# A change to a kernel

A Trainium2 kernel in raw Bass. Each change is traced through the code before it is run; then its result is given, and at the end why.

## The inputs

From the reference program:

~~~python
kernel_name = 'mk_prb_d1_jaxref_r4_7d77a6'
~~~

The reference program's inputs, by name, type and shape:

~~~text
L0_attn_queries: float32 [4, 1024, 256]
L0_attn_Wq: float32 [256, 1024]
L0_attn_Wkv: float32 [256, 2048]
L0_attn_Wout: float32 [1024, 256]
L0_attn_bout: float32 [256]
L0_ffn_w_gate: float32 [704, 256]
L0_ffn_w_up: float32 [704, 256]
L0_ffn_w_down: float32 [256, 704]
~~~

## The kernel

This version passes the check below. Parts that the changes do not touch are left out, as marked.

~~~python
from contextlib import ExitStack
import numpy as np
import concourse.bass as bass
from concourse import mybir
F32 = mybir.dt.float32
F32R = mybir.dt.float32r
I32 = mybir.dt.int32
ALU = mybir.AluOpType
ACT = mybir.ActivationFunctionType
AX = mybir.AxisListType
P = 128
BATCH, SEQ, D = 4, 1024, 256
HEADS, DH, ROT = 16, 64, 32
INNER = HEADS * DH
FF = 704
BLOCK16 = 16
TOK = BATCH * SEQ
TILES = TOK // P
DC = D // P
FT = -(-FF // P)
FPAD = FT * P
FH = FF // 2
PAIRS = INNER // P
STEPS = BATCH * PAIRS
QT = SEQ // P
WP = 3 * P
GRP = 4
GCOL = GRP * P
SCALE = DH ** -0.5
EPS = 1e-5
EXPONENT = 0x7F800000
ROUND_AT = 1.5 * 2.0 ** 22
TIE_DOWN = 1.0 + 2.0 ** -21
HI, LO = 0, 1
PARTS = ((HI, HI), (LO, HI), (HI, LO))
class Chain:
    def __init__(self, eng, sem):
        self.eng, self.sem, self.base, self.n = eng, sem, 0, 0
    def turn(self, base):
        self.base, self.n = base, 0
# ... lines 41 to 43 left out
    def wait(self):
        self.eng.wait_ge(self.sem, self.base + self.n)
    def link(self, ins, beside=None):
# ... lines 47 to 50 left out
def blocks(ap):
    return ap.rearrange("p (n c) -> p n c", c=BLOCK16)
def spread(ap):
    return ap.unsqueeze(2).to_broadcast([P, ap.shape[1], BLOCK16])
# ... lines 55 to 83 left out
SCALE_OPS = 4
X_OPS = SCALE_OPS + 2
H_OPS = SCALE_OPS + 3
def weights_part(nc, sb, psum, sem, io, kept):
# ... lines 88 to 105 left out
    turned, high_out, low_out = sem("w_turned"), sem("w_high_out"), sem("w_low_out")
# ... lines 107 to 119 left out
    with nc.Block() as block:
        @block.sync
        def _(sp):
            full = FF // P
            for w, name in enumerate(("w_gate", "w_up")):
                rows = w_in[:, w, :].rearrange("p (t k) -> p t k", k=D)
                sp.dma_start(rows[:, 0:full, :],
                             io[name][0:full * P, :].rearrange("(t p) k -> p t k", p=P)).then_inc(w_ff_in[w], 16)
                sp.dma_start(rows[0:FF - full * P, full, :], io[name][full * P:FF, :]).then_inc(w_ff_in[w], 16)
            sp.dma_start(wd_in[:, :].rearrange("p (o k) -> p o k", o=DC)[:, :, 0:FF],
                         io["w_down"].rearrange("(o p) k -> p o k", p=P)).then_inc(w_ff_in[2], 16)
            sp.dma_start(ident[:, :], io["tables"][:, 0:P]).then_inc(tables_in, 16)
            sp.dma_start(x_all[:, :].rearrange("p (t d) -> p t d", d=D),
                         io["x"].rearrange("(t p) d -> p t d", p=P)).then_inc(x_in, 16)
            sp.dma_start(kept["bout"][:, :].rearrange("p (t d) -> p t d", d=D)[:, 0, :],
                         io["bout"].partition_broadcast(P)).then_inc(tables_in, 16)
            sp.dma_start(kept["rope"][:, :], io["tables"][:, P:]).then_inc(tables_in, 16)
            sp.dma_start(wo_in[:, :].rearrange("p (c n) -> p c n", c=PAIRS),
                         io["Wout"].rearrange("(c p) n -> p c n", p=P)).then_inc(wo_loaded, 16)
            for pr in range(PAIRS):
                u = pr % 2
                if pr >= 2:
                    sp.wait_ge(wp_low, pr - 1)
                sp.dma_start(wp_in[:, u, :], io["w_pairs"][pr]).then_inc(wp_loaded[u], 16)
                if pr >= 1:
                    sp.wait_ge(wp_low, pr)
                    sp.dma_start(io["wp_scratch"][pr - 1], wp_hl[:, 1 - u, :, :].bitcast(F32)).then_inc(wp_stored[1 - u], 16)
            sp.wait_ge(wp_low, PAIRS)
            sp.dma_start(io["wp_scratch"][PAIRS - 1], wp_hl[:, 1, :, :].bitcast(F32)).then_inc(wp_stored[1], 16)
            for u in range(2):
                sp.wait_ge(wp_stored[u], 16 * PAIRS // 2)
            sp.wait_ge(tables_in, 48)
        @block.gpsimd
        def _(pool):
            used, full = FF % P, FF // P
            nc.gpsimd.memset(w_in[used:P, :, full * D:FT * D], 0.0).then_inc(pads, 1)
            pool.wait_ge(pads, 1)
            nc.gpsimd.memset(wd_in[:, :].rearrange("p (o k) -> p o k", o=DC)[:, :, FF:FPAD], 0.0).then_inc(pads, 1)
            for pr in range(PAIRS):
                u = pr % 2
                pool.wait_ge(wp_high, pr + 1)
                nc.gpsimd.tensor_tensor(wp_hl[:, u, LO, :], wp_in[:, u, :], wp_hl[:, u, HI, :].bitcast(F32),
                                        ALU.subtract).then_inc(wp_low, 1)
            pool.wait_ge(wo_high, 1)
            nc.gpsimd.tensor_tensor(wo[:, LO, :], wo_in[:, :], wo[:, HI, :].bitcast(F32), ALU.subtract)
        @block.vector
        def _(dve):
            chain = Chain(dve, chain_s)
            def low_parts(n):
                dve.wait_ge(high_out, n + 1)
                for src, dst in outputs(n, *units[n]):
                    last = nc.vector.tensor_tensor(dst[LO], src, dst[HI].bitcast(F32), ALU.subtract)
                last.then_inc(low_out, 1)
            def statistics(k):
                if k == 0:
                    dve.wait_ge(x_in, 16)
                for t in range(GRP * k, GRP * (k + 1)):
                    nc.vector.bn_stats(stats[:, t, :], x_all[:, t * D:(t + 1) * D]).then_inc(stats_done, 1)
            dve.wait_ge(pads, 2)
            beside = [lambda k=k: statistics(k) for k in range(TILES // GRP)]
            for w in range(2):
                dve.wait_ge(w_ff_in[w], 32)
                block_scales(nc, chain, w_in[:, w, :], tmp)
                round_blocks(nc, chain, w_in[:, w, :], wq8[:, w, :], tmp).then_inc(quantised, 1)
                if w == 1:
                    low_parts(0)
                    low_parts(1)
            dve.wait_ge(w_ff_in[2], 16)
            block_scales(nc, chain, wd_in[:, :], tmp, beside[0:4])
            low_parts(2)
            low_parts(3)
            round_blocks(nc, chain, wd_in[:, :], wd8[:, :], tmp, beside[4:8]).then_inc(quantised, 1)
            dve.wait_ge(tables_in, 48)
            for t in range(1, GRP):
                nc.vector.tensor_copy(kept["bout"][:, t * D:(t + 1) * D], kept["bout"][:, 0:D])
            dve.wait_ge(stats_done, TILES)
            v = nc.vector
            even, odd = stats[:, :, 1], stats[:, :, 4]
            total, diff, spread, var, root = (a[:, :] for a in ln)
            chain.link(v.tensor_tensor(total, even, odd, ALU.add))
            chain.link(v.tensor_scalar(mean[:, :], total, 0.5, None, ALU.mult))
            chain.link(v.tensor_tensor(diff, even, odd, ALU.subtract))
            chain.link(v.tensor_tensor(spread, stats[:, :, 2], stats[:, :, 5], ALU.add))
            chain.link(v.scalar_tensor_tensor(out=diff, in0=diff, scalar=0.25, in1=diff, op0=ALU.mult, op1=ALU.mult))
            chain.link(v.scalar_tensor_tensor(out=var, in0=spread, scalar=1.0 / D, in1=diff, op0=ALU.mult, op1=ALU.add))
            v.tensor_scalar(var, var, EPS, None, ALU.add).then_inc(var_ready, 1)
            dve.wait_ge(sd_ready, 1)
            chain.link(v.reciprocal(root, root))
            chain.link(v.tensor_tensor(total, root, root, ALU.mult))
            chain.link(v.scalar_tensor_tensor(out=total, in0=total, scalar=-0.5, in1=var, op0=ALU.mult, op1=ALU.mult))
            chain.link(v.scalar_tensor_tensor(out=rstd[:, :], in0=total, scalar=1.5, in1=root, op0=ALU.add, op1=ALU.mult))
            for n in range(4, len(units)):
                low_parts(n)
        @block.scalar
        def _(act):
            def high_parts(n):
                act.wait_ge(turned, n + 1)
                for src, dst in outputs(n, *units[n]):
                    last = nc.scalar.activation(dst[HI], src, ACT.Copy)
                last.then_inc(high_out, 1)
            def high_pair(pr):
                u = pr % 2
                act.wait_ge(wp_loaded[u], 16 * (pr // 2 + 1))
                if pr >= 2:
                    act.wait_ge(wp_stored[u], 16 * (pr // 2))
                nc.scalar.activation(wp_hl[:, u, HI, :], wp_in[:, u, :], ACT.Copy).then_inc(wp_high, 1)
            for pairs, tiles in (((0, 1), (0, 1)), ((2, 3), (2, 3)), ((4, 5, 6, 7), ())):
                for pr in pairs:
                    high_pair(pr)
                for n in tiles:
                    high_parts(n)
            act.wait_ge(wo_loaded, 16)
            nc.scalar.activation(wo[:, HI, :], wo_in[:, :], ACT.Copy).then_inc(wo_high, 1)
            for n in range(4, len(units)):
                high_parts(n)
            act.wait_ge(var_ready, 1)
            nc.scalar.activation(ln[4][:, :], ln[3][:, :], ACT.Sqrt).then_inc(sd_ready, 1)
        @block.tensor
        def _(pe):
            pe.wait_ge(tables_in, 48)
            for n, (kind, w, c) in enumerate(units):
                pe.wait_ge(quantised, w + 1 if kind == "gu" else 3)
                if n >= 2:
                    pe.wait_ge(low_out, n - 1)
                dst = ps[n % 2]
                if kind == "gu":
                    for t in range(FT):
                        last = nc.tensor.transpose(dst[:, t * P:(t + 1) * P],
                                                   wq8[:, w, t * D + c * P:t * D + (c + 1) * P], ident[:, :])
                else:
                    for j in range(c, min(c + 4, FT)):
                        for o in range(DC):
                            at = (j - c) * D + o * P
                            last = nc.tensor.transpose(dst[:, at:at + P],
                                                       wd8[:, o * FPAD + j * P:o * FPAD + (j + 1) * P], ident[:, :])
                last.then_inc(turned, 1)
def ffn_part(nc, sb, psum, sem, io, kept):
    NG = TILES // GRP
# ... lines 258 to 297 left out
    def ahead(g, k):
        return type(g) is not int or g + k < NG
    def h_tmp(t):
        return tmp[0], scales[:, t % 2, :], *tmp[2:]
    def x_parts(t):
        for to, c0 in ((xnT, 0), (xqT, 2 * P)):
            yield to[:, t], x_ps[:, c0:c0 + 2 * P].rearrange("p (c n) -> p c n", c=DC)
    with nc.Block() as block:
        @block.vector
        def _(dve):
# ... lines 308 to 337 left out
            def low_h(n):
                dve.wait_ge(h_high, n + 1)
                nc.vector.tensor_tensor(hT[:, LO, :, :], turn[:, 0:FPAD].rearrange("p (c n) -> p c n", c=FT),
                                        hT[:, HI, :, :].bitcast(F32), ALU.subtract).then_inc(h_low, 1)
            def add_rest(g, u, t):
                dve.wait_ge(down_done, g * GRP + t + 1)
                dve.wait_ge(bias_added, g + 1)
                if not (type(g) is int and g * GRP + t < 2):
                    dve.wait_ge(res_stored[t % 2], 16 * (g * 2 + t // 2))
                nc.vector.tensor_tensor(res[:, t % 2, :], down_ps[:, 0:D], xb[:, u, t * D:(t + 1) * D],
                                        ALU.add).then_inc(res_ready, 1)
            def group(g, u):
                chain.turn(first_ops + g * GRP * H_OPS)
                for t in range(GRP):
                    n = g * GRP + t
                    early = type(n) is int and n < 2
                    later = []
                    if t == 0 and ahead(g, 2):
# ... lines 356 to 366 left out
                    if not early:
                        low_h(n - 2)
                    if not (type(n) is int and n == 0):
                        dve.wait_ge(hq_ready, n)
                    scaled, masked, bounded, summed, _, _ = round_steps(nc.vector, nc.vector, h[:, :], hq[:, 0:FF], h_tmp(t))
# ... lines 372 to 400 left out
        def _(pool):
            chain = Chain(pool, pool_chain)
            def x_steps_of(g, u):
                scaled, _, _, added, rounded, last = round_steps(nc.gpsimd, nc.vector, xn[:, u, :], xq[:, u, :], xtmp)
                def scale():
                    pool.wait_ge(x_steps, X_OPS * (g - 1) + SCALE_OPS)
                    scaled().then_inc(y_ready, 1)
                def add_and_subtract():
                    chain.turn((g - 1) * 2)
                    pool.wait_ge(x_steps, X_OPS * g)
                    chain.link(added())
                    chain.link(rounded())
                return scale, add_and_subtract, lambda: last().then_inc(group_ready, 1)
            def round_h(n, t):
                *_, rounded, last = round_steps(nc.gpsimd, nc.vector, h[:, :], hq[:, 0:FF], h_tmp(t))
                pool.wait_ge(h_summed, n + 1)
                rounded().then_inc(h_rounded, 1)
                if not (type(n) is int and n == 0):
                    pool.wait_ge(h_turned, n)
                pool.wait_ge(h_rounded, n + 1)
                last().then_inc(hq_ready, 1)
            def bias(g, u):
                nc.gpsimd.tensor_tensor(xb[:, u, :], x_all[:, bass.ds(g * GRP * D, GRP * D)], kept["bout"][:, :],
                                        ALU.add).then_inc(bias_added, 1)
            def group(g, u):
                x_work = x_steps_of(g + 2, u) if ahead(g, 2) else (None,) * 3
                for t in range(GRP):
                    if t == GRP - 1 and ahead(g, 1) and not (type(g) is int and g == 0):
                        pool.wait_ge(res_ready, g * GRP)
                    if t and x_work[t - 1]:
                        x_work[t - 1]()
                    if t == GRP - 1 and ahead(g, 1):
                        bias(g + 1, 1 - u)
                    round_h(g * GRP + t, t)
            for work in x_steps_of(1, 1):
                work()
            bias(0, 0)
            groups(pool, group)
        @block.scalar
        def _(act):
            def high_x(n, t):
                act.wait_ge(x_turned, n + 1)
                if t == 0 and not (type(n) is int and n == 0):
                    act.wait_ge(xn_stored, 4 * n)
                for to, src in x_parts(t):
                    ins = nc.scalar.activation(to[:, HI], src, ACT.Copy)
                ins.then_inc(x_high, 1)
            def high_h(n):
                act.wait_ge(h_turned, n + 1)
                if not (type(n) is int and n == 0):
                    act.wait_ge(down_done, n)
                nc.scalar.activation(hT[:, HI, :, :], turn[:, 0:FPAD].rearrange("p (c n) -> p c n", c=FT),
                                     ACT.Copy).then_inc(h_high, 1)
            def silu(n):
                act.wait_ge(gate_up, n + 1)
                if not (type(n) is int and n == 0):
                    act.wait_ge(h_done, n)
                nc.scalar.activation(sg[:, :].rearrange("p (a n) -> p a n", a=2), gate_ps[:, :, 0:FH],
                                     ACT.Silu).then_inc(silu_done, 1)
            def group(g, u):
                for t in range(GRP):
                    n = g * GRP + t
                    if t + 1 < GRP or ahead(g, 1):
                        silu(n + 1)
                    if ahead(g, 1):
                        high_x(n + GRP, t)
                    if not (type(n) is int and n == 0):
                        high_h(n - 1)
            for t in range(GRP):
                high_x(t, t)
            silu(0)
            groups(act, group)
            high_h(TILES - 1)
        @block.tensor
        def _(pe):
            def turn_x(n, u, t):
                if not (type(n) is int and n == 0):
                    pe.wait_ge(x_low, n)
                for i, src in enumerate((xn, xq)):
                    for c in range(DC):
                        ins = nc.tensor.transpose(x_ps[:, (DC * i + c) * P:(DC * i + c + 1) * P],
                                                  src[:, u, t * D + c * P:t * D + (c + 1) * P], ident[:, :])
                ins.then_inc(x_turned, 1)
            def gate_and_up(n, t):
                pe.wait_ge(x_low, n + 1)
                for w, ps in enumerate((gate_ps, up_ps)):
                    if not (type(n) is int and n == 0):
                        pe.wait_ge(h_done if w else silu_done, n)
                    for a in range(2):
                        k = 0
                        for xs, ws in PARTS:
                            for c in range(DC):
                                ins = nc.tensor.matmul(ps[:, a, 0:FH], xqT[:, t, xs, c, :],
                                                       wgT[:, ws, c, w, a * FH:(a + 1) * FH],
                                                       start=k == 0, stop=k == 3 * DC - 1)
                                k += 1
                ins.then_inc(gate_up, 1)
            def turn_h(n):
                pe.wait_ge(hq_ready, n + 1)
                for j in range(FT):
                    ins = nc.tensor.transpose(turn[:, j * P:(j + 1) * P], hq[:, j * P:(j + 1) * P], ident[:, :])
                ins.then_inc(h_turned, 1)
            def down(n):
                pe.wait_ge(h_low, n + 1)
                if not (type(n) is int and n == 0):
                    pe.wait_ge(res_ready, n)
                k = 0
                for hs, ws in PARTS:
                    for j in range(FT):
                        ins = nc.tensor.matmul(down_ps[:, 0:D], hT[:, hs, j, :], wdT[:, ws, j * D:(j + 1) * D],
                                               start=k == 0, stop=k == 3 * FT - 1)
                        k += 1
                ins.then_inc(down_done, 1)
            def group(g, u):
                for t in range(GRP):
# ... lines 516 to 518 left out
                    if ahead(g, 1):
                        if t == 0:
                            pe.wait_ge(group_ready, g + 1)
                        turn_x(n + GRP, 1 - u, t)
                    if not (type(n) is int and n < 2):
                        down(n - 2)
                    if not (type(n) is int and n == 0):
                        turn_h(n - 1)
            pe.wait_ge(pad_zero, 1)
# ... lines 528 to 536 left out
        def _(sp):
            def store_x(g):
                sp.wait_ge(x_low, (g + 1) * GRP)
                sp.dma_start(io["xn_scratch"][bass.ds(g * GRP, GRP)].rearrange("t p n -> p t n"),
                             xnT[:, :, :, :, :].rearrange("p t h c n -> p t (h c n)").bitcast(F32)).then_inc(xn_stored, 16)
            def group(g, more):
                for t in range(GRP):
                    n = g * GRP + t
                    if more and t == GRP - 2:
                        store_x(g + 1)
                    sp.wait_ge(res_ready, n + 1)
                    sp.dma_start(io["part_scratch"][bass.ds(n, 1)].rearrange("t p n -> p (t n)"),
                                 res[:, t % 2, :]).then_inc(res_stored[t % 2], 16)
            store_x(0)
            with sp.Fori(0, NG - 1) as g:
                group(g, True)
            group(NG - 1, False)
            sp.wait_ge(xn_stored, 16 * NG)
            for u in range(2):
                sp.wait_ge(res_stored[u], 16 * TILES // 2)
def attention_part(nc, sb, psum, sem, io, kept):
    ident, rope = kept["ident"], kept["rope"]
    xT = sb("xT", [P, QT, 2, DC, P], F32R)
    w = [sb(f"w{i}", [P, 2, DC, WP], F32R) for i in range(2)]
    q_hl = [sb(f"q_hl{i}", [P, 2, SEQ], F32R) for i in range(2)]
    k_hi = [sb(f"k_hi{i}", [P, 2, SEQ], F32R) for i in range(2)]
    k_lo = [sb(f"k_lo{i}", [P, 2, SEQ], F32R) for i in range(2)]
    v_hl = [sb(f"v_hl{i}", [P, QT, 2, 2, DH], F32R) for i in range(2)]
    prob = [sb(f"prob{i}", [P, SEQ], F32) for i in range(2)]
    pT = [sb(f"pT{i}", [P, 2, QT, GCOL], F32R) for i in range(2)]
    ab = sb("ab", [P, 2, 4, 2, ROT], F32)
    yrot = sb("yrot", [P, 2, 4, 2, DH], F32)
    neg_max = sb("neg_max", [P, 2], F32)
    sums = sb("sums", [P, 2 * GRP], F32)
    inv_sum = sb("inv_sum", [P, 2 * GRP], F32)
    lowsum = sb("lowsum", [DH, GCOL], F32)
    o_raw = sb("o_raw", [P, 2, GCOL], F32)
    inv_row = sb("inv_row", [P, 2, GCOL], F32)
    o_norm = sb("o_norm", [P, 2, GCOL], F32)
    s_ps = [psum(f"s_ps{i}", [P, 2, 512], F32) for i in range(2)]
    t_ps = [psum(f"t_ps{i}", [P, 512], F32) for i in range(2)]
    o_ps = psum("o_ps", [P, 512], F32)
    a_ps = psum("a_ps", [P, 512], F32)
    x_loaded = [sem(f"x_loaded{t}") for t in range(QT)]
    w_loaded = [sem(f"w_loaded{i}") for i in range(2)]
    scored, max_done, exp_done = sem("scored"), sem("max_done"), sem("exp_done")
    turned, high_out, low_out = sem("p_turned"), sem("p_high_out"), sem("p_low_out")
    pv_done, low_moved, o_added, normed = sem("pv_done"), sem("low_moved"), sem("o_added"), sem("normed")
    inv_done, inv_stored = sem("inv_done"), sem("inv_stored")
    inv_spread = [sem(f"inv_spread{i}") for i in range(2)]
    o_stored = [sem(f"o_stored{i}") for i in range(2)]
    projected, products, rotated, passed = sem("projected"), sem("products"), sem("rotated"), sem("passed")
    v_high, v_low = sem("v_high"), sem("v_low")
    qk_turned, qk_high, qk_low = sem("qk_turned"), sem("qk_high"), sem("qk_low")
    PROJECT = {slot: t for t, slot in enumerate((0, 1, 3, 5, 7, 9, 10, 11))}
    TURN = {slot: t for t, slot in enumerate((2, 4, 6, 8, 10, 11, 12, 13))}
    LAST_TURN = max(TURN)
    assert LAST_TURN < 2 * QT - 2
    def turn_at(i, last):
        if i not in TURN or last:
            return None
        return 0 if i == LAST_TURN else 1 if i in PROJECT or i + 1 == LAST_TURN else 2
    def so_far(slots, i):
        return sum(slot <= i for slot in slots)
    def group_of(first, gg, back):
        return not first or gg >= back
    def steps(eng, half_step):
        half_step(0, 0, True, False)
        half_step(1, 1, False, False)
        with eng.Fori(1, STEPS // 2 - 1) as n:
            half_step(n * 2, 0, False, False)
            half_step(n * 2 + 1, 1, False, False)
        half_step(STEPS - 2, 0, False, False)
        half_step(STEPS - 1, 1, False, True)
    def q_view(ap):
        return ap[:, 0:2 * P].rearrange("p (c n) -> p c n", c=2)
    def k_view(ap):
        return ap[:, 2 * P:4 * P].rearrange("p (c n) -> p c n", c=2)
    with nc.Block() as block:
        @block.tensor
        def _(pe):
            def project(s, a, t):
                pe.wait_ge(x_loaded[t], 16 * (s + 1))
                pe.wait_ge(w_loaded[a], 8 * (s - a) + 16)
                if not (type(s) is int and s == 0 and t == 0):
                    pe.wait_ge(v_low, s * QT + t)
                k = 0
                for xs, ws in PARTS:
                    for c in range(DC):
                        ins = nc.tensor.matmul(a_ps[:, 0:WP], xT[:, t, xs, c, :], w[a][:, ws, c, :],
                                               start=k == 0, stop=k == 3 * DC - 1)
                        k += 1
                ins.then_inc(projected, 1)
            def turn(s, t, bank):
                pe.wait_ge(rotated, s * QT + t + 1)
                pe.wait_ge(passed, s * QT + t + 1)
                for c in range(4):
                    ins = nc.tensor.transpose(bank[:, c * P:(c + 1) * P],
                                              yrot[:, t % 2, c, :, :].rearrange("p k d -> p (k d)"), ident[:, :])
                ins.then_inc(qk_turned, 1)
            def turn_beside(s, t, projections):
                pe.wait_ge(v_low, s * QT + projections)
                pe.wait_ge(qk_low, s * QT + t)
                turn(s, t, a_ps)
            def scores(a, i, at):
                for half in range(2):
                    for n, k in enumerate((k_hi[a], k_lo[a])):
                        ins = nc.tensor.matmul(s_ps[at % 2][:, half, :], q_hl[a][:, i // QT, (i % QT) * P:(i % QT + 1) * P],
                                               k[:, i // QT, half * 512:(half + 1) * 512], start=n == 0, stop=n == 1)
                ins.then_inc(scored, 1)
            def values(first_step, s, gg, j, va, head, buf):
                if j == 0:
                    pe.wait_ge(low_out, 32 * s + 8 * gg)
                    if group_of(first_step, gg, 2):
                        pe.wait_ge(o_added, 4 * s + gg - 1)
                for kt in (2 * j, 2 * j + 1):
                    for part in (HI, LO):
                        ins = nc.tensor.matmul(o_ps[:, :], v_hl[va][:, kt, head, :, :].rearrange("p h d -> p (h d)"),
                                               pT[buf][:, part, kt, :], start=kt == 0 and part == HI,
                                               stop=kt == QT - 1 and part == LO)
                ins.then_inc(pv_done, 1)
            def half_step(s, a, first, last):
                for i in range(2 * QT):
                    pe.wait_ge(exp_done, 16 * s + i + 1)
                    if i < 2 * QT - 2:
                        scores(a, i + 2, i)
                    elif not last:
                        if i == 2 * QT - 2:
                            pe.wait_ge(qk_low, (s + 2) * QT)
                        scores(1 - a, i + 2 - 2 * QT, i)
                    for half in range(3):
                        if half == turn_at(i, last):
                            turn_beside(s + 1, TURN[i], so_far(PROJECT, i - 1))
                        if half == 2:
                            break
                        if not (first and i == 0):
                            pe.wait_ge(low_out, 32 * s + 2 * (i - 1) + half + 1)
                        for k in range(4):
                            kt = 4 * half + k
                            ins = nc.tensor.transpose(t_ps[half][:, k * P:(k + 1) * P],
                                                      prob[i % 2][:, kt * P:(kt + 1) * P], ident[:, :])
                        ins.then_inc(turned, 1)
                    gg, j = divmod(i, GRP)
                    if group_of(first, gg, 1):
                        va, head = (a, (gg - 1) // 2) if gg else (1 - a, 1)
                        values(first, s, gg, j, va, head, (gg + 1) % 2)
                    if i in PROJECT and not last:
                        pe.wait_ge(qk_low, (s + 1) * QT + so_far(TURN, i))
                        project(s + 1, 1 - a, PROJECT[i])
            project(0, 0, 0)
            for t in range(QT):
                if t + 1 < QT:
                    project(0, 0, t + 1)
                if t >= 2:
                    pe.wait_ge(qk_low, t - 1)
                turn(0, t, t_ps[t % 2])
            pe.wait_ge(qk_low, QT)
            scores(0, 0, 0)
            scores(0, 1, 1)
            steps(pe, half_step)
            for j in range(GRP):
                values(False, STEPS, 0, j, 1, 1, 1)
        @block.scalar
        def _(act):
            def split_v(s, a, t, first):
                act.wait_ge(projected, s * QT + t + 1)
                plain = a_ps[:, 0:4 * DH].rearrange("p (c k n) -> p c k n", c=4, k=1)[:, :, :, ROT:DH]
                nc.scalar.activation(yrot[:, t % 2, :, :, ROT:DH], plain.to_broadcast([P, 4, 2, DH - ROT]),
                                     ACT.Copy).then_inc(passed, 1)
                if not first:
                    act.wait_ge(pv_done, 16 * (s - 1) + t // 2 - 3)
                nc.scalar.activation(v_hl[a][:, t, :, HI, :], a_ps[:, 2 * P:3 * P].rearrange("p (c n) -> p c n", c=2),
                                     ACT.Copy).then_inc(v_high, 1)
            def split_qk(s, a, t, bank):
                act.wait_ge(qk_turned, s * QT + t + 1)
                nc.scalar.activation(q_hl[a][:, :, t * P:(t + 1) * P], q_view(bank), ACT.Copy, scale=SCALE)
                nc.scalar.activation(k_hi[a][:, :, t * P:(t + 1) * P], k_view(bank), ACT.Copy).then_inc(qk_high, 1)
            def exponent(n, i):
                act.wait_ge(max_done, n)
                nc.scalar.activation(prob[i % 2][:, :], s_ps[i % 2][:, :, :].rearrange("p a n -> p (a n)"), ACT.Exp,
                                     bias=neg_max[:, i % 2:i % 2 + 1],
                                     accum_out=sums[:, i % 8:i % 8 + 1]).then_inc(exp_done, 1)
            def move_low(groups):
                act.wait_ge(pv_done, groups * GRP)
                nc.scalar.activation(lowsum[:, :], o_ps[DH:P, :], ACT.Copy).then_inc(low_moved, 1)
            def half_step(s, a, first, last):
                for i in range(2 * QT):
                    gg, j = divmod(i, GRP)
                    if j == 0 and group_of(first, gg, 2):
                        move_low(4 * s + gg - 1)
                    if not (last and i == 2 * QT - 1):
                        exponent(16 * s + i + 2, i + 1)
                    for half in range(3):
                        if half == turn_at(i, last):
                            split_qk(s + 1, 1 - a, TURN[i], a_ps)
                        if half == 2:
                            break
                        act.wait_ge(turned, 32 * s + 2 * i + half + 1)
                        nc.scalar.activation(pT[gg % 2][:, HI, 4 * half:4 * half + 4, j * P:(j + 1) * P],
                                             t_ps[half][:, :].rearrange("p (k n) -> p k n", k=4),
                                             ACT.Copy).then_inc(high_out, 1)
                    if i in PROJECT and not last:
                        split_v(s + 1, 1 - a, PROJECT[i], first)
            split_v(0, 0, 0, True)
            for t in range(QT):
                if t + 1 < QT:
                    split_v(0, 0, t + 1, True)
                split_qk(0, 0, t, t_ps[t % 2])
            exponent(1, 0)
            steps(act, half_step)
            move_low(4 * STEPS - 1)
            move_low(4 * STEPS)
        @block.vector
        def _(dve):
            def rotate(s, a, t):
                dve.wait_ge(v_high, s * QT + t + 1)
                cs = rope[:, t * 2 * ROT:(t + 1) * 2 * ROT].rearrange("p (k c n) -> p k c n", k=1, c=2)
                src = a_ps[:, 0:4 * DH].rearrange("p (c k n) -> p c k n", c=4, k=1)
                nc.vector.tensor_tensor(ab[:, t % 2, :, :, :], src[:, :, :, 0:ROT].to_broadcast([P, 4, 2, ROT]),
                                        cs.to_broadcast([P, 4, 2, ROT]), ALU.mult).then_inc(products, 1)
                nc.vector.tensor_tensor(v_hl[a][:, t, :, LO, :], a_ps[:, 2 * P:3 * P].rearrange("p (c n) -> p c n", c=2),
                                        v_hl[a][:, t, :, HI, :].bitcast(F32), ALU.subtract).then_inc(v_low, 1)
            def split_qk(s, a, t, bank):
                dve.wait_ge(qk_high, s * QT + t + 1)
                q = q_hl[a][DH:P, :, t * P:(t + 1) * P]
                nc.vector.scalar_tensor_tensor(out=q, in0=q_view(bank)[DH:P], scalar=SCALE, in1=q.bitcast(F32),
                                               op0=ALU.mult, op1=ALU.subtract)
                nc.vector.tensor_tensor(k_lo[a][:, :, t * P:(t + 1) * P], k_view(bank),
                                        k_hi[a][:, :, t * P:(t + 1) * P].bitcast(F32), ALU.subtract).then_inc(qk_low, 1)
            def maximum(n, i):
                dve.wait_ge(scored, n)
                nc.vector.tensor_reduce(neg_max[:, i % 2:i % 2 + 1], s_ps[i % 2][:, :, :], axis=AX.XY, op=ALU.max,
                                        negate=True).then_inc(max_done, 1)
            def add_low(groups, head, buf, free):
                dve.wait_ge(low_moved, groups)
                if free:
                    dve.wait_ge(normed, groups - 2)
                nc.vector.tensor_tensor(o_raw[head * DH:(head + 1) * DH, buf, :], o_ps[0:DH, :], lowsum[:, :],
                                        ALU.add).then_inc(o_added, 1)
            def invert(groups, buf, free):
                dve.wait_ge(exp_done, GRP * groups)
                if free:
                    dve.wait_ge(normed, groups - 2)
                nc.vector.reciprocal(inv_sum[:, buf * GRP:(buf + 1) * GRP],
                                     sums[:, buf * GRP:(buf + 1) * GRP]).then_inc(inv_done, 1)
            def half_step(s, a, first, last):
                for i in range(2 * QT):
                    gg, j = divmod(i, GRP)
                    if j == 0:
                        if group_of(first, gg, 2):
                            add_low(4 * s + gg - 1, (gg // 2 + 1) % 2, gg % 2, group_of(first, gg, 4))
                        if group_of(first, gg, 1):
                            invert(4 * s + gg, (gg + 1) % 2, group_of(first, gg, 3))
                    if not (last and i >= 2 * QT - 2):
                        maximum(16 * s + i + 3, i)
                    if turn_at(i, last) in (0, 1):
                        split_qk(s + 1, 1 - a, TURN[i], a_ps)
                    for half in range(2):
                        dve.wait_ge(high_out, 32 * s + 2 * i + half + 1)
                        to = pT[gg % 2][:, :, 4 * half:4 * half + 4, j * P:(j + 1) * P]
                        nc.vector.tensor_tensor(to[:, LO], t_ps[half][:, :].rearrange("p (k n) -> p k n", k=4),
                                                to[:, HI].bitcast(F32), ALU.subtract).then_inc(low_out, 1)
                    if turn_at(i, last) == 2:
                        split_qk(s + 1, 1 - a, TURN[i], a_ps)
                    if i in PROJECT and not last:
                        rotate(s + 1, 1 - a, PROJECT[i])
            rotate(0, 0, 0)
            for t in range(QT):
                if t + 1 < QT:
                    rotate(0, 0, t + 1)
                split_qk(0, 0, t, t_ps[t % 2])
            maximum(1, 0)
            maximum(2, 1)
            steps(dve, half_step)
            add_low(4 * STEPS - 1, 1, 0, True)
            invert(4 * STEPS, 1, True)
            add_low(4 * STEPS, 1, 1, True)
        @block.gpsimd
        def _(pool):
            def add_products(s, t):
                pool.wait_ge(products, s * QT + t + 1)
                pairs = ab[:, t % 2, :, :, :].rearrange("p c k (j e) -> p c k j e", e=2)
                out = yrot[:, t % 2, :, :, 0:ROT].rearrange("p c k (j e) -> p c k j e", e=2)
                for e in range(2):
                    cos, sin = pairs[:, :, 0:1, :, e], pairs[:, :, 1:2, :, 1 - e]
                    twice = [P, 4, 2, ROT // 2]
                    ins = nc.gpsimd.tensor_tensor(out[:, :, :, :, e], cos.to_broadcast(twice), sin.to_broadcast(twice), ALU.add)
                ins.then_inc(rotated, 1)
                pool.wait_ge(rotated, s * QT + t + 1)
            def normalise(groups, head, buf, loads, free):
                pool.wait_ge(o_added, groups)
                pool.wait_ge(inv_spread[buf], 16 * loads)
                if free:
                    pool.wait_ge(o_stored[buf], 16 * (loads - 1))
                rows = slice(head * DH, (head + 1) * DH)
                nc.gpsimd.tensor_tensor(o_norm[rows, buf, :], o_raw[rows, buf, :], inv_row[rows, buf, :],
                                        ALU.mult).then_inc(normed, 1)
                pool.wait_ge(normed, groups)
            def half_step(s, a, first, last):
                for i in range(2 * QT):
                    gg, j = divmod(i, GRP)
                    if j == 0 and group_of(first, gg, 2):
                        normalise(4 * s + gg - 1, (gg // 2 + 1) % 2, gg % 2, 2 * s + gg // 2, group_of(first, gg, 4))
                    if i in PROJECT and not last:
                        add_products(s + 1, PROJECT[i])
            for t in range(QT):
                add_products(0, t)
            steps(pool, half_step)
            normalise(4 * STEPS - 1, 1, 0, 2 * STEPS, True)
            normalise(4 * STEPS, 1, 1, 2 * STEPS, True)
        @block.sync
        def _(sp):
# ... lines 849 to 851 left out
            def load_x(at, t):
                sp.dma_start(xT[:, t, :, :, :].rearrange("p h c n -> p (h c n)").bitcast(F32),
                             io["xn_scratch"][bass.ds(at, 1)].rearrange("t p n -> p (t n)")).then_inc(x_loaded[t], 16)
            def spread(groups, buf, head):
                sp.wait_ge(inv_done, groups)
                sp.dma_start(io["inv_scratch"][buf].rearrange("(j p) -> p j", p=P),
                             inv_sum[:, buf * GRP:(buf + 1) * GRP],
                             allow_slow_non_contiguous=True).then_inc(inv_stored, 16)
                sp.wait_ge(inv_stored, 16 * groups)
                sp.dma_start(inv_row[head * DH:(head + 1) * DH, buf, :],
                             io["inv_scratch"][buf].partition_broadcast(DH)).then_inc(inv_spread[buf], 16)
            def store(groups, s, head, buf):
                sp.wait_ge(normed, groups)
                sp.dma_start(io["o_scratch"][bass.ds(s, 1), head * DH:(head + 1) * DH, buf * GCOL:(buf + 1) * GCOL].rearrange("s p n -> p (s n)"),
                             o_norm[head * DH:(head + 1) * DH, buf, :]).then_inc(o_stored[buf], 16)
            def half_step(n, a, first, more):
                s = n * 2 + a
                if more:
                    w_at, x_at = (n + 1) * 2 % PAIRS + a, [(n + 1) // (PAIRS // 2) * QT + t for t in range(QT)]
                    if type(n) is not int:
                        w_at, x_at = sp.snap(w_at), [sp.snap(x) for x in x_at]
                if more:
                    sp.wait_ge(projected, QT * (s + 1))
                    load_w(w_at, a)
                for gg in range(4):
                    if group_of(first, gg, 1):
                        spread(4 * s + gg, (gg + 1) % 2, (gg - 1) // 2 % 2)
                    if more:
                        for t in (2 * gg, 2 * gg + 1):
                            sp.wait_ge(projected, QT * (s + 1) + t + 1)
                            load_x(x_at[t], t)
                    if group_of(first, gg, 2):
                        store(4 * s + gg - 1, s if gg >= 2 else s - 1, (gg // 2 + 1) % 2, gg % 2)
            for a in range(2):
                load_w(a, a)
# ... lines 887 to 903 left out
def output_part(nc, sb, psum, sem, io, kept):
    wo = kept["wo"]
    o_in = [sb(f"o_in{i}", [P, PAIRS, GCOL], F32) for i in range(2)]
    o_hl = [sb(f"o_hl{i}", [P, 2, PAIRS, GCOL], F32R) for i in range(2)]
    rest = [sb(f"rest{i}", [P, GRP, D], F32) for i in range(2)]
    out = [sb(f"out{i}", [P, GRP, D], F32) for i in range(2)]
# ... lines 910 to 920 left out
    with nc.Block() as block:
        @block.sync
        def _(sp):
            def load(b, u, first):
                if not first:
                    sp.wait_ge(o_low, GRP * (b * 2 + u - 1))
                sp.dma_start(o_in[u][:, :, :], io["o_scratch"][bass.ds(b * PAIRS, PAIRS), :, u * GCOL:(u + 1) * GCOL]
                             .rearrange("s p n -> p s n")).then_inc(o_loaded[u], 16)
                if not first:
                    sp.wait_ge(out_ready, GRP * (b * 2 + u - 1))
                sp.dma_start(rest[u][:, :, :], io["part_scratch"][bass.ds((b * 2 + u) * GRP, GRP)]
                             .rearrange("t p n -> p t n")).then_inc(rest_loaded[u], 16)
            def store(b, u):
                sp.wait_ge(out_ready, GRP * (b * 2 + u + 1))
                sp.dma_start(io["out"][bass.ds((b * 2 + u) * GRP, GRP)].rearrange("t p n -> p t n"),
                             out[u][:, :, :]).then_inc(stored[u], 16)
            load(0, 0, True)
            load(0, 1, True)
            with sp.Fori(0, BATCH - 1) as b:
                for u in range(2):
                    load(b + 1, u, False)
                    store(b, u)
            store(BATCH - 1, 0)
            store(BATCH - 1, 1)
            for u in range(2):
                sp.wait_ge(stored[u], 16 * BATCH)
        @block.scalar
        def _(act):
            def step(b, u, first):
                act.wait_ge(o_loaded[u], 16 * (b + 1))
                if not first:
                    act.wait_ge(mult_done, GRP * (b * 2 + u - 1))
                for t in range(GRP):
                    nc.scalar.activation(o_hl[u][:, HI, :, t * P:(t + 1) * P], o_in[u][:, :, t * P:(t + 1) * P],
                                         ACT.Copy).then_inc(o_high, 1)
            turns(act, step)
        @block.vector
        def _(dve):
            def split(n, u):
                for t in range(GRP):
                    cols = slice(t * P, (t + 1) * P)
                    dve.wait_ge(o_high, n * GRP + t + 1)
                    nc.vector.tensor_tensor(o_hl[u][:, LO, :, cols], o_in[u][:, :, cols],
                                            o_hl[u][:, HI, :, cols].bitcast(F32), ALU.subtract).then_inc(o_low, 1)
            def sums(b, u, first):
                dve.wait_ge(rest_loaded[u], 16 * (b + 1))
                if not first:
                    dve.wait_ge(stored[u], 16 * b)
                for t in range(GRP):
                    dve.wait_ge(mult_done, (b * 2 + u) * GRP + t + 1)
                    nc.vector.tensor_tensor(out[u][:, t, :], ps[t][:, 0:D], rest[u][:, t, :], ALU.add).then_inc(out_ready, 1)
            split(0, 0)
            split(1, 1)
            sums(0, 0, True)
            split(2, 0)
            sums(0, 1, True)
            split(3, 1)
            sums(1, 0, False)
            with dve.Fori(2, BATCH) as b:
                split(b * 2, 0)
                sums(b - 1, 1, False)
                split(b * 2 + 1, 1)
                sums(b, 0, False)
            sums(BATCH - 1, 1, False)
        @block.tensor
        def _(pe):
            def step(b, u, first):
                for t in range(GRP):
                    pe.wait_ge(o_low, (b * 2 + u) * GRP + t + 1)
                    if not (first and u == 0):
                        pe.wait_ge(out_ready, (b * 2 + u - 1) * GRP + t + 1)
                    k = 0
                    for os, ws in PARTS:
                        for c in range(PAIRS):
                            ins = nc.tensor.matmul(ps[t][:, 0:D], o_hl[u][:, os, c, t * P:(t + 1) * P],
                                                   wo[:, ws, c * D:(c + 1) * D], start=k == 0, stop=k == 3 * PAIRS - 1)
                            k += 1
                    ins.then_inc(mult_done, 1)
            turns(pe, step)
def build(nc, io):
    with ExitStack() as whole:
        def keep(name, shape, dt):
            return whole.enter_context(nc.sbuf_tensor(name, shape, dt))
        def sem(name):
            return whole.enter_context(nc.semaphore(name))
# ... lines 1006 to 1010 left out
        def part(body):
            with ExitStack() as ctx:
                body(nc,
                     lambda name, shape, dt: ctx.enter_context(nc.sbuf_tensor(name, shape, dt)),
                     lambda name, shape, dt: ctx.enter_context(nc.psum_tensor(name, shape, dt)),
                     sem, io, kept)
        with ExitStack() as early:
            def hold(name, shape, dt):
                kept[name] = early.enter_context(nc.sbuf_tensor(name, shape, dt))
# ... lines 1020 to 1036 left out
def kernel(L0_attn_queries, L0_attn_Wq, L0_attn_Wkv, L0_attn_Wout, L0_attn_bout, L0_ffn_w_gate, L0_ffn_w_up, L0_ffn_w_down):
# ... lines 1038 to 1055 left out
    io = {k[len("in_"):]: nc.dram_tensor(k, a.shape, F32, kind="ExternalInput").ap() for k, a in arrays.items()}
    io["out"] = nc.dram_tensor("out", (TILES, P, D), F32, kind="ExternalOutput").ap()
    io["wp_scratch"] = nc.dram_tensor("wp_scratch", (PAIRS, P, 2, DC * WP), F32).ap()
    io["xn_scratch"] = nc.dram_tensor("xn_scratch", (TILES, P, 2 * DC * P), F32).ap()
    io["part_scratch"] = nc.dram_tensor("part_scratch", (TILES, P, D), F32).ap()
    io["o_scratch"] = nc.dram_tensor("o_scratch", (STEPS, P, SEQ), F32).ap()
    io["inv_scratch"] = nc.dram_tensor("inv_scratch", (2, GCOL), F32).ap()
# ... lines 1063 to 1066 left out
~~~

## The check

Each version is built for the chip and then run in the instruction-level simulator with its race detector on. The run must end, and the outputs must be finite and agree with the reference within bounds. A version can fail by a data race, a semaphore race, a deadlock, NaN or inf, wrong values, a read of memory that it has not written, or a refusal by the build. The simulator fills memory that was never written with NaN and refuses most reads of bytes that still belong to an earlier tile. The race detector takes semaphore waits and drains, with what follows from them, as order. Queue order serves between TensorE's matmuls and transposes, except in the row-tile case below; on another engine it does not order a compute instruction's write after an earlier compute instruction's read, whatever the distance. It also counts as data races, when nothing orders them, two engines on one PSUM bank and 32-partition quadrant, reads included; two matmuls from different row tiles of one tiling mode into one bank and quadrant; and two Pool instructions in which different Q7 cores both read or both write the same 16 partitions, the cores being counted from each operand's start partition. A wait on an engine's compute instruction covers its earlier compute instructions. Most reads of SBUF or PSUM bytes last written under another tensor's name are refused, padding included.

## Change 1, to the kernel above

~~~diff
--- before.py
+++ after.py
@@ -561,9 +561,9 @@
     q_hl = [sb(f"q_hl{i}", [P, 2, SEQ], F32R) for i in range(2)]
     k_hi = [sb(f"k_hi{i}", [P, 2, SEQ], F32R) for i in range(2)]
     k_lo = [sb(f"k_lo{i}", [P, 2, SEQ], F32R) for i in range(2)]
-    v_hl = [sb(f"v_hl{i}", [P, QT, 2, 2, DH], F32R) for i in range(2)]
+    v = [sb(f"v{i}", [P, QT, 2, DH], F32) for i in range(2)]
     prob = [sb(f"prob{i}", [P, SEQ], F32) for i in range(2)]
-    pT = [sb(f"pT{i}", [P, 2, QT, GCOL], F32R) for i in range(2)]
+    pT = [sb(f"pT{i}", [P, QT, GCOL], F32) for i in range(2)]
     ab = sb("ab", [P, 2, 4, 2, ROT], F32)
     yrot = sb("yrot", [P, 2, 4, 2, DH], F32)
     neg_max = sb("neg_max", [P, 2], F32)
@@ -580,13 +580,13 @@
     x_loaded = [sem(f"x_loaded{t}") for t in range(QT)]
     w_loaded = [sem(f"w_loaded{i}") for i in range(2)]
     scored, max_done, exp_done = sem("scored"), sem("max_done"), sem("exp_done")
-    turned, high_out, low_out = sem("p_turned"), sem("p_high_out"), sem("p_low_out")
+    turned, first_out, second_out = sem("p_turned"), sem("p_first_out"), sem("p_second_out")
     pv_done, low_moved, o_added, normed = sem("pv_done"), sem("low_moved"), sem("o_added"), sem("normed")
     inv_done, inv_stored = sem("inv_done"), sem("inv_stored")
     inv_spread = [sem(f"inv_spread{i}") for i in range(2)]
     o_stored = [sem(f"o_stored{i}") for i in range(2)]
     projected, products, rotated, passed = sem("projected"), sem("products"), sem("rotated"), sem("passed")
-    v_high, v_low = sem("v_high"), sem("v_low")
+    v_copied = sem("v_copied")
     qk_turned, qk_high, qk_low = sem("qk_turned"), sem("qk_high"), sem("qk_low")
     PROJECT = {slot: t for t, slot in enumerate((0, 1, 3, 5, 7, 9, 10, 11))}
     TURN = {slot: t for t, slot in enumerate((2, 4, 6, 8, 10, 11, 12, 13))}
@@ -619,7 +619,7 @@
                 pe.wait_ge(x_loaded[t], 16 * (s + 1))
                 pe.wait_ge(w_loaded[a], 8 * (s - a) + 16)
                 if not (type(s) is int and s == 0 and t == 0):
-                    pe.wait_ge(v_low, s * QT + t)
+                    pe.wait_ge(products, s * QT + t)
                 k = 0
                 for xs, ws in PARTS:
                     for c in range(DC):
@@ -635,7 +635,7 @@
                                               yrot[:, t % 2, c, :, :].rearrange("p k d -> p (k d)"), ident[:, :])
                 ins.then_inc(qk_turned, 1)
             def turn_beside(s, t, projections):
-                pe.wait_ge(v_low, s * QT + projections)
+                pe.wait_ge(products, s * QT + projections)
                 pe.wait_ge(qk_low, s * QT + t)
                 turn(s, t, a_ps)
             def scores(a, i, at):
@@ -646,14 +646,13 @@
                 ins.then_inc(scored, 1)
             def values(first_step, s, gg, j, va, head, buf):
                 if j == 0:
-                    pe.wait_ge(low_out, 32 * s + 8 * gg)
+                    pe.wait_ge(first_out, 16 * s + 4 * gg)
+                    pe.wait_ge(second_out, 16 * s + 4 * gg)
                     if group_of(first_step, gg, 2):
                         pe.wait_ge(o_added, 4 * s + gg - 1)
-                for kt in (2 * j, 2 * j + 1):
-                    for part in (HI, LO):
-                        ins = nc.tensor.matmul(o_ps[:, :], v_hl[va][:, kt, head, :, :].rearrange("p h d -> p (h d)"),
-                                               pT[buf][:, part, kt, :], start=kt == 0 and part == HI,
-                                               stop=kt == QT - 1 and part == LO)
+                for side in range(2):
+                    ins = nc.tensor.matmul(o_ps[side * DH:(side + 1) * DH, :], v[va][:, 2 * j + side, head, :],
+                                           pT[buf][:, 2 * j + side, :], start=j == 0, stop=j == GRP - 1)
                 ins.then_inc(pv_done, 1)
             def half_step(s, a, first, last):
                 for i in range(2 * QT):
@@ -670,7 +669,7 @@
                         if half == 2:
                             break
                         if not (first and i == 0):
-                            pe.wait_ge(low_out, 32 * s + 2 * (i - 1) + half + 1)
+                            pe.wait_ge(second_out if half else first_out, 16 * s + i)
                         for k in range(4):
                             kt = 4 * half + k
                             ins = nc.tensor.transpose(t_ps[half][:, k * P:(k + 1) * P],
@@ -705,14 +704,16 @@
                                      ACT.Copy).then_inc(passed, 1)
                 if not first:
                     act.wait_ge(pv_done, 16 * (s - 1) + t // 2 - 3)
-                nc.scalar.activation(v_hl[a][:, t, :, HI, :], a_ps[:, 2 * P:3 * P].rearrange("p (c n) -> p c n", c=2),
-                                     ACT.Copy).then_inc(v_high, 1)
+                nc.scalar.activation(v[a][:, t, :, :], a_ps[:, 2 * P:3 * P].rearrange("p (c n) -> p c n", c=2),
+                                     ACT.Copy).then_inc(v_copied, 1)
             def split_qk(s, a, t, bank):
                 act.wait_ge(qk_turned, s * QT + t + 1)
                 nc.scalar.activation(q_hl[a][:, :, t * P:(t + 1) * P], q_view(bank), ACT.Copy, scale=SCALE)
                 nc.scalar.activation(k_hi[a][:, :, t * P:(t + 1) * P], k_view(bank), ACT.Copy).then_inc(qk_high, 1)
             def exponent(n, i):
                 act.wait_ge(max_done, n)
+                if not (type(n) is int and n <= 2):
+                    act.wait_ge(turned, 2 * (n - 2))
                 nc.scalar.activation(prob[i % 2][:, :], s_ps[i % 2][:, :, :].rearrange("p a n -> p (a n)"), ACT.Exp,
                                      bias=neg_max[:, i % 2:i % 2 + 1],
                                      accum_out=sums[:, i % 8:i % 8 + 1]).then_inc(exp_done, 1)
@@ -731,10 +732,11 @@
                             split_qk(s + 1, 1 - a, TURN[i], a_ps)
                         if half == 2:
                             break
-                        act.wait_ge(turned, 32 * s + 2 * i + half + 1)
-                        nc.scalar.activation(pT[gg % 2][:, HI, 4 * half:4 * half + 4, j * P:(j + 1) * P],
-                                             t_ps[half][:, :].rearrange("p (k n) -> p k n", k=4),
-                                             ACT.Copy).then_inc(high_out, 1)
+                        if half == 0:
+                            act.wait_ge(turned, 32 * s + 2 * i + 1)
+                            nc.scalar.activation(pT[gg % 2][:, 0:4, j * P:(j + 1) * P],
+                                                 t_ps[0][:, :].rearrange("p (k n) -> p k n", k=4),
+                                                 ACT.Copy).then_inc(first_out, 1)
                     if i in PROJECT and not last:
                         split_v(s + 1, 1 - a, PROJECT[i], first)
             split_v(0, 0, 0, True)
@@ -749,13 +751,11 @@
         @block.vector
         def _(dve):
             def rotate(s, a, t):
-                dve.wait_ge(v_high, s * QT + t + 1)
+                dve.wait_ge(v_copied, s * QT + t + 1)
                 cs = rope[:, t * 2 * ROT:(t + 1) * 2 * ROT].rearrange("p (k c n) -> p k c n", k=1, c=2)
                 src = a_ps[:, 0:4 * DH].rearrange("p (c k n) -> p c k n", c=4, k=1)
                 nc.vector.tensor_tensor(ab[:, t % 2, :, :, :], src[:, :, :, 0:ROT].to_broadcast([P, 4, 2, ROT]),
                                         cs.to_broadcast([P, 4, 2, ROT]), ALU.mult).then_inc(products, 1)
-                nc.vector.tensor_tensor(v_hl[a][:, t, :, LO, :], a_ps[:, 2 * P:3 * P].rearrange("p (c n) -> p c n", c=2),
-                                        v_hl[a][:, t, :, HI, :].bitcast(F32), ALU.subtract).then_inc(v_low, 1)
             def split_qk(s, a, t, bank):
                 dve.wait_ge(qk_high, s * QT + t + 1)
                 q = q_hl[a][DH:P, :, t * P:(t + 1) * P]
@@ -791,11 +791,9 @@
                         maximum(16 * s + i + 3, i)
                     if turn_at(i, last) in (0, 1):
                         split_qk(s + 1, 1 - a, TURN[i], a_ps)
-                    for half in range(2):
-                        dve.wait_ge(high_out, 32 * s + 2 * i + half + 1)
-                        to = pT[gg % 2][:, :, 4 * half:4 * half + 4, j * P:(j + 1) * P]
-                        nc.vector.tensor_tensor(to[:, LO], t_ps[half][:, :].rearrange("p (k n) -> p k n", k=4),
-                                                to[:, HI].bitcast(F32), ALU.subtract).then_inc(low_out, 1)
+                    dve.wait_ge(turned, 32 * s + 2 * i + 2)
+                    nc.vector.tensor_copy(pT[gg % 2][:, 4:8, j * P:(j + 1) * P],
+                                          t_ps[1][:, :].rearrange("p (k n) -> p k n", k=4)).then_inc(second_out, 1)
                     if turn_at(i, last) == 2:
                         split_qk(s + 1, 1 - a, TURN[i], a_ps)
                     if i in PROJECT and not last:
~~~

### Trace

1. The hunks in order.
 - Buffers: `v_hl` becomes `v[i]` [P, 8, 2, 64] F32, and `pT[i]` becomes [P, 8, 512] F32. The high/low axis goes from both.
 - Semaphores: `high_out, low_out` become `first_out, second_out`; `v_high, v_low` become `v_copied`.
 - `project` and `turn_beside`: the wait on `v_low` becomes a wait on `products`.
 - `values`: waits on both new semaphores, then issues two matmuls, to `o_ps[0:64]` (even kt) and `o_ps[64:128]` (odd kt).
 - PE transposes: the wait on `t_ps[half]` is per half.
 - `split_v`: one copy of V. `exponent`: an added wait on `turned`.
 - ACT copies `t_ps[0]` only, and DVE copies `t_ps[1]` only, straight after `turned`.
 - `rotate`: waits on `v_copied`, and the subtract for the low part is gone.

2. Leftover names. The printed lines of `attention_part` hold no further use of `v_hl`, `v_high`, `v_low`, `high_out` or `low_out`. The left-out lines of the sync block (849-851 with `load_w`, and 887-903) cannot be checked. Space: each `pT` shrinks from 32768 to 16384 bytes per partition, and each V buffer from 8192 to 4096.

3. Arithmetic of `values`. Before, columns 0-63 of the stationary operand were V high and 64-127 V low, and `add_low` summed the two partition halves of `o_ps`. Now the lower half sums kt = 0, 2, 4, 6 and the upper half kt = 1, 3, 5, 7; `add_low` gives their sum, which is the full product. For j = 0..3, `2 * j + side` covers 0..7 once. fp32 operands on both sides keep the precision that the high/low split supplied.

4. Do the two accumulation groups in bank `o_ps` clear each other? Both set `start=j == 0`. Side 0 writes quadrants 0 and 1, side 1 quadrants 2 and 3. The Trainium skill's PSUM page says that the clear covers the bank times the quadrants written and that groups in different quadrants of one bank are independent. The second start leaves side 0's bits alone.

5. Legality of these matmuls. The contraction is 128 partitions, M = 64, N = 512 fp32 = 2048 bytes, one bank. The output starts at partition 0 or 64, both allowed column positions. Both matmuls span the same rows, so there is no row-tile conflict, and different column tiles may use one bank on disjoint partitions. Stationary `v[va][:, kt, head, :]` is [128, 64] contiguous and moving `pT[buf][:, kt, :]` is [128, 512] contiguous; both are F32.

6. Is `pT` complete before `values`? ACT increments `first_out` once per i, and DVE `second_out` once per i, so 16 each per step. At s = 0, gg = 1, the wait is 4 on each: i = 0..3 written. At s = 5, gg = 0: 80, all of step 4. In the tail, `values(False, STEPS, 0, ...)` waits for 512 = 16 * 32. The two copies cover kt 0-3 and 4-7. Every tile read is written.

7. Is `pT` overwritten while being read? At group gg, i = 4gg, ACT writes buffer gg % 2 after `turned` reaches 32s + 2i + 1, and DVE after 32s + 2i + 2. On PE those transposes come after `values` of i - 1, the last reader of that buffer. Matmuls complete in program order, and a wait on a PE instruction covers earlier ones. Ordered for both writers.

8. `t_ps` reuse. Half 0 at i waits for `first_out` ≥ 16s + i, which is ACT's copy at i - 1; half 1 waits for DVE's in the same way. For s = 0, i = 0 the wait is skipped, but PE has waited for `qk_low` ≥ 8, after both engines' prologue reads. Each bank in the steps now has one reader, so ACT and DVE do not meet there.

9. `prob` reuse. ACT no longer waits on half 1's transposes before copying, so could exp overwrite `prob` under PE? Call n writes global row n - 1, whose buffer last held row n - 3. Both halves of row n - 3 raise `turned` to 2(n - 2), exactly the added wait. n = 3 waits for 2; n = 17 (s = 0, i = 15) waits for 30, rows 0..14. Calls 1 and 2 are first uses and skip it.

10. V's bytes. `values` for step s first reads `v[a]` at gg = 1, after `first_out` ≥ 16s + 4; ACT issued every `split_v(s)` earlier, during step s - 1 or the prologue, so the wait covers it. Overwriting: `split_v(s + 1, ...)` waits for `pv_done` ≥ 16s + t // 2 - 3. Step 0 makes 12 calls, so before step s there are 16s - 4, and the gg = 0 call j brings 16s - 3 + j. Tile t is last read at j = t // 2. The count matches, and kt 2j and 2j + 1 are still read in call j.

11. `a_ps` after the removed subtract. `products` is now the last DVE read in `rotate`, and it follows `v_copied`, which covers both ACT reads of `split_v`. `project(s + 1, t)` waits for 8(s + 1) + t, so all earlier tiles are done. In the prologue, t = 1 waits for 1. `turn_beside` at i = 10 has `so_far(PROJECT, 9)` = 6 projections, matching tiles 0..5 already issued. The wait closes reads and collisions alike.

12. `ab` and `yrot`. For tile 2 at i = 3, `project` waits for `qk_low` past turn 0, which followed `rotated` for tile 0, so Pool has read `ab[0]`. The removed waits did not carry this. `yrot[t % 2]` is rewritten only after `projected` or `products` of t, and turn t - 2 precedes that projection on PE.

13. Other things the removed waits might have ordered.
 - `s_ps`: PE waits for `exp_done`, which follows `max_done`.
 - `sums`: DVE issues `invert` before the `maximum` calls that release the next overwriting exps.
 - `lowsum` and `o_ps`: `values` at j = 0 still waits for `o_added`, and `move_low` for `pv_done`.

14. Deadlock? Take s = 1, i = 10, where `turn_at` is 1. ACT's exp of row 11 waits for `turned` = 52, row 9's transposes, which need `second_out` ≥ 25, DVE's copy at i = 8. PE then does half 0, `turn_beside`, half 1. ACT copies half 0, then splits; DVE splits, then waits for half 1. Before half 1 PE needs only DVE's previous copy. For i = 2 (`turn_at` 2), DVE copies first and splits afterwards, matching PE. At i = 13 (`turn_at` 0) all three put the split first. In the last step no turns occur. No cycle appears.

15. DVE's `tensor_copy` reads one fp32 PSUM input and writes [128, 4, 128] to SBUF; legal. Every semaphore waited on has one incrementing engine and a monotone count.

16. No fault found. The riskiest new access is exp's overwrite of `prob`, closed by `act.wait_ge(turned, 2 * (n - 2))`; next comes the pair of groups in `o_ps`, closed by the quadrant rule. What remains is the builder's treatment of fp32 column tiles and the unseen lines. The expectation is that the check passes.

Verdict before the run: it passes the check (chance of passing: 87 in 100).

### Result

The version passed the check. It also gave the right result on a Trainium2 chip.

## Why change 1 passed

A near version failed with a data race:

~~~text
RaceCondition: Single-core race (core 0)
WRITE(prob0) without proper synchronization with prior op READ(prob0) which is PE instruction #2033, but this WRITE is only synchronized with PE instructions through #2032.
Prior Instruction I-4042 :  PE Matmult wait:S[p_second_out]>=12 out=[dt.float32@t_ps1_set:[[512, 128], [1, 128]]] in=[dt.float32@ident_set:[[128, 128], [1, 128]], dt.float32@prob0_set+512:[[1024, 128], [1, 128]]] start_tensor_calc=True stop_tensor_calc=True is_transpose=True tile_size=(128, 128) tile_position=(0, 0) 
[cut]
~~~

From that version to this one:

~~~diff
--- before.py
+++ after.py
@@ -713,4 +713,6 @@
             def exponent(n, i):
                 act.wait_ge(max_done, n)
+                if not (type(n) is int and n <= 2):
+                    act.wait_ge(turned, 2 * (n - 2))
                 nc.scalar.activation(prob[i % 2][:, :], s_ps[i % 2][:, :, :].rearrange("p a n -> p (a n)"), ACT.Exp,
                                      bias=neg_max[:, i % 2:i % 2 + 1],
~~~

The change breaks most easily at the overwrite of `prob`. `exponent` call n writes the row that follows row n - 2, into the buffer that row n - 3 used. PE transposes that older row in two halves, and the second half's transposes read it last.

In the kernel before the change, ACT copied both halves itself and waited for `turned` up to `32 * s + 2 * i + half + 1`. That wait came before the next exp into the same buffer, so it covered both halves. The change leaves ACT only half 0, with a wait for `32 * s + 2 * i + 1`. Where no later ACT wait covers them by chance, such as the wait on `projected` in `split_v`, the half 1 transposes of that row are then no longer ordered before the exp.

`act.wait_ge(turned, 2 * (n - 2))` restores the order: rows 0 to n - 3 give exactly 2(n - 2) increments.

The near version lacks only these lines. Its message shows it: the write of `prob0` is ordered through PE #2032, while the reader is #2033, a transpose with `wait:S[p_second_out]>=12` into `t_ps1` that reads `prob0` from offset 512. That is the first transpose of half 1 at s = 0, i = 12, so half 0 was covered and half 1 was not. The rule comes from the message and the code: another engine's write over bytes that PE has read needs order, by semaphore waits or drains and what follows from them, that covers PE's last earlier read.

The trace in hindsight. The forecast was right. Step 9 decided it: it asked whether exp could overwrite `prob` under PE once ACT lost the half 1 wait, and closed it with the added wait, whose values 2 for n = 3 and 30 for n = 17 recount correctly. Step 4's quadrant argument also holds by the Trainium skill.

Step 10's count also holds: step 0 makes 12 calls and each later step 16, so before step s there are 16s - 4. 

The result settles the doubt over fp32 column tiles in the build and on the chip. Step 2 rested partly on left-out sync lines.

To carry over. When a change moves one of two PSUM evacuations to another engine, check which later overwrites of the transposes' source relied on the removed wait, and recount the wait that replaces it against the last reader.
